# A change to a kernel

A Trainium2 kernel in raw Bass. Each change is traced through the code before it is run; then its result is given, and at the end why.

## The inputs

From the reference program:

~~~python
kernel_name = 'mk_xattn_ffn_d1_seqx_r8_8c7588'
~~~

The reference program's inputs, by name, type and shape:

~~~text
x: float32 [128, 64, 128]
ctx_1024: float32 [128, 64, 128]
L0_xattn_wq: float32 [128, 128]
L0_xattn_bq: float32 [128]
L0_xattn_wk: float32 [128, 128]
L0_xattn_bk: float32 [128]
L0_xattn_wv: float32 [128, 128]
L0_xattn_bv: float32 [128]
L0_xattn_wo: float32 [128, 128]
L0_xattn_bo: float32 [128]
L0_xattn_rel_emb: float32 [129, 8]
L0_ffn_w1s: float32 [128, 512]
L0_ffn_w2s: float32 [128, 512]
L0_ffn_w3s: float32 [512, 128]
L0_ffn_W1: float32 [8, 128, 512]
L0_ffn_W2: float32 [8, 128, 512]
L0_ffn_W3: float32 [8, 512, 128]
L0_ffn_Wg: float32 [128, 8]
~~~

## The kernel

This version passes the check below. Parts that the changes do not touch are left out, as marked.

~~~python
from contextlib import ExitStack
import concourse.bass as bass
# ... lines 3 to 8 stand in the diff
ACT = mybir.ActivationFunctionType
AX = mybir.AxisListType.X
BATCHES, SEQ, DIM = 128, 64, 128
HEADS, HEAD = 16, 8
TOKENS = BATCHES * SEQ
TILES = TOKENS // P
GROUP_TILES = 4
GTOK = GROUP_TILES * P
GB = GTOK // SEQ
GROUPS = TOKENS // GTOK
QUADS, QH = HEADS // 4, 4
MAX_REL = 64
NREL = 2 * MAX_REL
INTER = 512
IC = INTER // P
EXPERTS = 8
RTILE = 256
ROUTED_TILES = TOKENS // RTILE + EXPERTS - 1
# ... lines 27 to 37 stand in the diff
    sorted_x = nc.dram_tensor("sorted_x", [ROUTED_TILES * RTILE, DIM], F32).ap()
    sorted_y = nc.dram_tensor("sorted_y", [ROUTED_TILES * RTILE, DIM], F32).ap()
    v_groups = v_d.rearrange("(n t p) d -> n p t d", t=GROUP_TILES, p=P)
    v_keys = v_d.rearrange("(n b j) c -> n j b c", b=GB, j=SEQ)
    sorted_x_tiles = sorted_x.rearrange("(k t p) d -> k p t d", t=2, p=P)
    sorted_y_tiles = sorted_y.rearrange("(k t p) d -> k p t d", t=2, p=P)
    with ExitStack() as ctx:
        def sb(name, shape, dt=F32):
            return ctx.enter_context(nc.sbuf_tensor(name, shape, dt))
        def sem(name):
            return ctx.enter_context(nc.semaphore(name))
        ident = sb("ident", [P, P])
        ones = sb("ones", [P, 512])
        lower = sb("lower", [P, P])
        zero_row = sb("zero_row", [P, P])
        head_mask = sb("head_mask", [P, HEADS])
        quad_mask = sb("quad_mask", [P, QH])
# ... lines 55 to 60 stand in the diff
        bv_s, bo_s = sb("bv_s", [P, DIM]), sb("bo_s", [P, DIM])
        w1s_s, w2s_s = sb("w1s_s", [DIM, INTER]), sb("w2s_s", [DIM, INTER])
        w3s_s = sb("w3s_s", [P, IC, DIM])
        expert_down = sb("expert_down", [P, EXPERTS])
        tile_starts = sb("tile_starts", [P, TOKENS // RTILE])
# ... lines 66 to 72 stand in the diff
        work = sb("work", [P, 10240])
        def ring(at, n, size):
            return work[:, at:at + n * size].rearrange("p (s f) -> p s f", s=n)
        x_in, ctx_in, xn = ring(0, 4, GTOK), ring(2048, 4, GTOK), ring(4096, 2, GTOK)
        xn_t, ctx_t = ring(5120, 2, GTOK), ring(6144, 2, GTOK)
        q_out, k_out, v_out = ring(7168, 2, GTOK), ring(8192, 2, GTOK), ring(9216, 2, GTOK)
# ... lines 79 to 84 stand in the diff
        ln_rstd = sb("ln_rstd", [P, 4, GROUP_TILES])
        eps_s = sb("eps_s", [P, 1])
        wait_word = sb("wait_word", [P, 2])
        parity = sb("parity", [P, 2])
        x_in3, attn_in = ring(0, 4, GTOK), ring(2048, 4, GTOK)
        xn3_t = ring(4096, 2, GTOK)
        logits = work[:, 5120:5120 + 512].rearrange("p (t e) -> p t e", e=EXPERTS)
# ... lines 92 to 106 left out
        expert_f = sb("expert_f", [P, ROUTED_TILES])
        expert_i = sb("expert_i", [P, ROUTED_TILES], I32)
# ... lines 109 to 131 stand in the diff
        rx_hi, rx_lo = sb("rx_hi", [P, 2, RTILE], F32R), sb("rx_lo", [P, 2, RTILE], F32R)
        ps = ctx.enter_context(nc.psum_tensor("ps", [P, 8, 512], F32))
        eps_made, sums_made = sem("eps_made"), sem("sums_made")
        consts_made, idents_made = sem("consts_made"), sem("idents_made")
        weights_loaded, zeros_stored = sem("weights_loaded"), sem("zeros_stored")
# ... lines 137 to 139 left out
        in_loaded = [sem(f"in_loaded{s}") for s in range(4)]
        stats_done, mv_done, std_done, rstd_done, ln_done = (sem(n) for n in (
# ... lines 142 to 150 stand in the diff
        k_loaded = [sem(f"k_loaded{s}") for s in range(2)]
        v_loaded = [sem(f"v_loaded{s}") for s in range(2)]
        k_expanded, k_expanded_act, v_expanded = sem("k_expanded"), sem("k_expanded_act"), sem("v_expanded")
# ... lines 154 to 178 left out
        block = ctx.enter_context(nc.Block())
        def pairs(eng, step, first, last):
            with eng.Fori(0, (last - first) // 2) as m:
                for par in range(2):
                    step(m * 2 + (first + par), (first + par) % 2)
        def fours(eng, step, first, last):
            with eng.Fori(0, (last - first) // 4) as m:
                for par in range(4):
                    step(m * 4 + (first + par), (first + par) % 4)
        def early(n, depth=2):
            return isinstance(n, int) and n < depth
        def first_use(quad, n):
            return isinstance(quad, int) and early(n)
        def quads(eng, body):
            body(0)
            with eng.Fori(0, QUADS - 1) as m:
                body(m + 1)
        def round_of(n, slot, depth=2):
            return (n - slot) // depth + 1
        @block.sync
        def _(sp):
# ... lines 200 to 221 left out
            for h in range(0, HEADS, 4):
                sp.dma_start(rel_rows[:, h:h + 4, :],
                             rel_emb[1:NREL + 1, :].rearrange("r (a d) -> r a d", a=1).to_broadcast([NREL, 4, HEAD]),
                             ).then_inc(weights_loaded, 16)
# ... lines 226 to 234 stand in the diff
                if not first_use(quad, n):
                    sp.wait_ge(k_expanded, quad * GROUPS + n - 1)
                    sp.wait_ge(k_expanded_act, quad * GROUPS + n - 1)
# ... lines 238 to 278 stand in the diff
                sp.wait_ge(attn_stored[s], QUADS * (16 * GROUPS // 2))
            def load_res(n, s):
                if not early(n, 4):
                    sp.wait_ge(x2_done, n - 3)
                sp.dma_start(x_in3[:, s, :].rearrange("p (t d) -> p t d", d=DIM), x_rows[n]).then_inc(res_loaded[s], 16)
                for quad in range(QUADS):
# ... lines 285 to 304 left out
            def step(k, s):
                if isinstance(k, int) and k >= ROUTED_TILES - 2:
                    down_expert = expert_of(k)
                else:
                    sp.wait_ge(rx_turned, k + 1)
                    load_rows(k + 2, s)
                    up_expert, down_expert = expert_of(k + 2), expert_of(k)
                    sp.wait_ge(rw_lo_made, k * 2 + 2)
                    load_up(up_expert, s)
                if not early(k):
                    sp.wait_ge(r_down_made, k - 1)
                load_down(down_expert, s)
                if not early(k):
                    store_tile(k - 2, s)
# ... lines 319 to 334 left out
        def _(pool):
            pool.memset(wg_s[:, :], 0.0)
            pool.memset(zero_row[:, :], 0.0).then_inc(consts_made, 1)
            pool.memset(ident[:, :], 0.0).then_inc(idents_made, 1)
            pool.memset(ones[:, :], 1.0).then_inc(idents_made, 1)
# ... lines 340 to 345 left out
            pool.affine_select(out=head_mask[:, :], in_=ones[:, 0:HEADS], compare_op=ALU.is_ge, fill=0.0,
                               base=0, pattern=[[-HEAD, HEADS]], channel_multiplier=1).then_inc(idents_made, 1)
            pool.wait_ge(idents_made, 6)
            pool.affine_select(out=head_mask[:, :], in_=head_mask[:, :], compare_op=ALU.is_ge, fill=0.0,
                               base=HEAD - 1, pattern=[[HEAD, HEADS]], channel_multiplier=-1).then_inc(idents_made, 1)
            pool.iota(expert_down[:, :], pattern=[[-1, EXPERTS]], base=EXPERTS, channel_multiplier=0,
                      allow_small_or_imprecise_dtypes=True).then_inc(idents_made, 1)
            pool.iota(tile_starts[:, :], pattern=[[RTILE, TOKENS // RTILE]], base=0, channel_multiplier=0,
# ... lines 354 to 370 stand in the diff
                if not early(g):
                    pool.wait_ge(attended, g - 1)
                for pair in range(2):
                    last = pool.tensor_tensor(v_exp[:, s, :, pair, :], v_g[:, s, :, :],
                                              sum_heads[:, pair:pair + 1, :].to_broadcast([P, GB, 32]), ALU.mult)
                last.then_inc(v_expanded, 1)
            def attend_quad(quad):
                def step(n, s):
                    pick_q(quad * GROUPS + n + 1, n + 1, 1 - s)
                    expand_v(quad * GROUPS + n, s)
                pick_q(quad * GROUPS, 0, 0)
                step(0, 0)
                step(1, 1)
                pairs(pool, step, 2, GROUPS - 2)
                step(GROUPS - 2, 0)
                expand_v(quad * GROUPS + GROUPS - 1, 1)
            quads(pool, attend_quad)
            def stage3(n, j):
                s = j % 2
                pool.wait_ge(res_loaded[j], round_of(n, j, 4) * (16 + 16 * QUADS))
# ... lines 391 to 400 left out
            pool.wait_ge(zeros_stored, 32)
# ... lines 402 to 406 left out
            for s in range(2):
                pool.wait_ge(ry_stored[s], 16 * ((ROUTED_TILES + 1 - s) // 2))
            for n in range(GROUPS):
# ... lines 410 to 412 left out
                for t in range(GROUP_TILES):
                    tt = n * GROUP_TILES + t
                    pool.indirect_dma_start(
                        out=y_in[:, s, t * DIM:(t + 1) * DIM], out_offset=None, in_=sorted_y,
                        in_offset=bass.IndirectOffsetOnAxis(ap=row_i[:, tt:tt + 1], axis=0)).then_inc(y_gathered[s], 16)
        @block.scalar
        def _(act):
# ... lines 420 to 423 left out
            def copy_in(n, s):
                act.wait_ge(in_transposed, n + 1)
                if not early(n):
# ... lines 427 to 440 stand in the diff
                act.wait_ge(v_copied, n + 1)
                act.dma_start(v_groups[n], v_out[:, s, :].rearrange("p (t d) -> p t d", d=DIM)).then_inc(kv_stored[s], 16)
            def step(n, j, last=False):
                if not last:
# ... lines 445 to 453 stand in the diff
                step(n, n)
# ... lines 455 to 463 stand in the diff
            def copy_prob_t(quad, n, s):
                act.wait_ge(prob_turned, quad * GROUPS + n + 1)
                if not first_use(quad, n):
                    act.wait_ge(attended, quad * GROUPS + n - 1)
                act.activation(prob_t[:, s, :].rearrange("p (r t) -> p r t", r=2), ps[:, 4:6, :],
                               ACT.Identity).then_inc(prob_t_copied, 1)
            def expand_k(quad, n, s):
                act.wait_ge(k_loaded[s], (quad * (GROUPS // 2) + round_of(n, s)) * 16)
                if not first_use(quad, n):
                    act.wait_ge(scored, quad * GROUPS + n - 1)
                out = k_exp[:, s, :].rearrange("p (b r j h) -> p b r j h", r=2, j=SEQ, h=2)
                for h in range(2, QH):
                    last = act.activation(out[:, :, h // 2, :, h % 2],
                                          k_g[:, s, :].rearrange("p (b j) -> p b j", j=SEQ), ACT.Identity,
                                          scale=quad_mask[:, h:h + 1])
                last.then_inc(k_expanded_act, 1)
            def attend_quad(quad):
# ... lines 481 to 487 stand in the diff
                    act.activation(
                        pos_t[:, k // (SEQ // 4), :].rearrange("p (b i) -> p i b", i=SEQ)[:, i:i + 4, :],
                        ps[:, k % 4, :].rearrange("p (i b) -> p i b", i=4), ACT.Identity).then_inc(pos_copied_act, 1)
                    if k == 0 and follows:
                        exp(quad - 1, GROUPS - 1, 1)
                    if k == 10 and follows:
                        copy_prob_t(quad - 1, GROUPS - 1, 1)
                    if k == 16:
                        expand_k(quad, 0, 0)
                    if k == 22:
                        expand_k(quad, 1, 1)
                exp(quad, 0, 0)
                expand_k(quad, 2, 0)
                def step(n, s):
                    copy_prob_t(quad, n - 2, s)
                    exp(quad, n - 1, 1 - s)
                    expand_k(quad, n + 1, 1 - s)
                step(2, 0)
                step(3, 1)
                pairs(act, step, 4, GROUPS - 2)
                step(GROUPS - 2, 0)
                copy_prob_t(quad, GROUPS - 3, 1)
                exp(quad, GROUPS - 2, 0)
# ... lines 511 to 515 left out
            for s in range(2):
                act.wait_ge(attn_stored[s], QUADS * (16 * GROUPS // 2))
            for m, w in enumerate((w1s_s, w2s_s)):
                act.activation(up_parts[:, m, 0, :], w[:, :], ACT.Identity).then_inc(w_hi_made, 1)
            def turned(n, s):
# ... lines 521 to 524 left out
                act.activation(xn3_t[:, s, :], ps[:, 2 + s, :], ACT.Identity).then_inc(xn3_t_copied, 1)
            def keep_xn(n, s):
                act.wait_ge(ln2, n + 1)
                act.activation(xn2[:, bass.ds(n * GTOK, GTOK)], xn3[:, s, :], ACT.Identity).then_inc(xn3_kept, 1)
            def step(n, j, last=False):
                if not last:
                    deviation(n + 1, (j + 1) % 4, mv2, std2)
                keep_xn(n, j % 2)
                turned(n, j % 2)
# ... lines 534 to 548 left out
            def high_w(k, s, m):
                act.wait_ge(up_loaded[s], round_of(k, s) * 32)
                if not early(k):
                    act.wait_ge(r_up_made, (k - 1) * IC)
                act.activation(r_up_parts[:, s, m, 0, :], (rw1, rw2)[m][:, s, :], ACT.Identity).then_inc(rw_hi_made, 1)
            def high_rx(k, s):
# ... lines 555 to 557 left out
                act.activation(rx_hi[:, s, :], ps[:, 6, 0:RTILE], ACT.Identity).then_inc(rx_hi_made, 1)
# ... lines 559 to 579 left out
        def _(pe):
            pe.wait_ge(qkv_weights_loaded, 16 * N_QKV_WEIGHTS)
            pe.wait_ge(idents_made, 7)
            def turn_in(n, j):
                s = j % 2
                pe.wait_ge(ctx_loaded[j], round_of(n, j, 4) * 16)
# ... lines 586 to 593 left out
            def project(n, s):
                pe.wait_ge(xn_t_copied, n + 1)
                pe.wait_ge(ctx_t_copied, n + 1)
                if not early(n, 1):
                    pe.wait_ge(q_copied, n)
                    pe.wait_ge(k_copied, n)
                    pe.wait_ge(v_copied, n)
                pe.matmul(ps[:, 2, :], wq_s[:, :], xn_t[:, s, :], start=True, stop=True).then_inc(q_projected, 1)
                pe.matmul(ps[:, 3, :], wk_s[:, :], ctx_t[:, s, :], start=True, stop=True).then_inc(k_projected, 1)
                for t in range(GROUP_TILES):
                    last = pe.matmul(ps[:, 4, t * P:(t + 1) * P], ctx_t[:, s, t * P:(t + 1) * P], wv_s[:, :],
                                     start=True, stop=True)
                last.then_inc(v_projected, 1)
            turn_in(0, 0)
            def step(n, j):
                turn_in(n + 1, (j + 1) % 4)
                project(n, j % 2)
            for n in range(4):
                step(n, n)
            fours(pe, step, 4, GROUPS - 4)
            for n in range(GROUPS - 4, GROUPS - 1):
                step(n, n % 4)
# ... lines 616 to 622 stand in the diff
            def score(quad, n, s):
                g = quad * GROUPS + n
                pe.wait_ge(pos_loaded[s], (quad * (GROUPS // 2) + round_of(n, s)) * 16)
                pe.wait_ge(q_picked, g + 1)
                pe.wait_ge(k_expanded, g + 1)
                pe.wait_ge(k_expanded_act, g + 1)
                if not early(n):
# ... lines 630 to 652 left out
            def attend(quad, n, s):
                g = quad * GROUPS + n
                pe.wait_ge(prob_t_copied, g + 1)
                pe.wait_ge(v_expanded, g + 1)
                if not first_use(quad, n):
                    pe.wait_ge(normed, g - 1)
                for b2 in range(2):
                    for pair in range(2):
                        for b4 in range(4):
                            b = 2 * b4 + b2
                            pe.matmul(ps[32 * b4:32 * b4 + 32, 6 + s, 64 * b2:64 * b2 + 64], v_exp[:, s, b, pair, :],
                                      prob_t[:, s, pair * GTOK + b * SEQ:pair * GTOK + (b + 1) * SEQ],
                                      start=(pair == 0), stop=(pair == 1), tile_position=(0, 32 * b4))
                for pair in range(2):
                    for b4 in range(4):
                        at = pair * GTOK + b4 * 2 * SEQ
                        last = pe.matmul(ps[32 * b4:32 * b4 + 32, 6 + s, P:2 * P], sum_heads[:, pair, :],
                                         prob_t[:, s, at:at + 2 * SEQ], start=(pair == 0), stop=(pair == 1),
                                         tile_position=(0, 32 * b4))
# ... lines 672 to 678 stand in the diff
                        pe.wait_ge(copied, quad * (POS_BANKS // 2) + ((k - 4) // 2 + 1))
                    elif follows and k % 2 == 0:
                        pe.wait_ge(shifted, quad * GROUPS - 1 + k // 2)
# ... lines 682 to 690 stand in the diff
                if follows:
                    attend(quad - 1, GROUPS - 2, 0)
                    attend(quad - 1, GROUPS - 1, 1)
                pe.wait_ge(pos_copied_act, quad * (POS_BANKS // 2) + POS_BANKS // 2)
                pe.wait_ge(pos_copied_dve, quad * (POS_BANKS // 2) + POS_BANKS // 2)
                score(quad, 0, 0)
                score(quad, 1, 1)
                turn_prob(quad, 0, 0)
                def step(n, s):
                    score(quad, n, s)
                    turn_prob(quad, n - 1, 1 - s)
                    attend(quad, n - 2, s)
                step(2, 0)
                step(3, 1)
                pairs(pe, step, 4, GROUPS)
# ... lines 706 to 709 left out
            pe.wait_ge(normed, QUADS * GROUPS)
            pe.wait_ge(zeros_stored, 32)
            def project_out(n, j):
                s = j % 2
                pe.wait_ge(res_loaded[j], round_of(n, j, 4) * (16 + 16 * QUADS))
# ... lines 715 to 735 left out
            def step(n, j):
                project_out(n, j)
                if not early(n, 2):
                    turn_xn(n - 2, j % 2)
                if not early(n, 3):
                    make_logits(n - 3, (j + 1) % 2)
# ... lines 742 to 751 left out
            pe.matmul(ps[:, 7, 0:EXPERTS], ones[:, 0:P], count[:, :], start=True, stop=True).then_inc(ranked, 1)
# ... lines 753 to 781 left out
            def turn_tile(k, s):
                pe.wait_ge(rx_loaded[s], round_of(k, s) * 16)
# ... lines 784 to 800 left out
            def r_down(k, s, ts=(0, 1)):
                if ts[0] == 0:
                    pe.wait_ge(down_loaded[s], round_of(k, s) * 16)
# ... lines 804 to 817 left out
            def step(k, s, last=False):
                r_up(k, s, (0, 1))
                r_down(k - 1, 1 - s, (0,))
                if not last:
                    turn_tile(k + 1, 1 - s)
                r_up(k, s, (2, 3))
                r_down(k - 1, 1 - s, (1,))
# ... lines 825 to 828 left out
            pe.wait_ge(ry_copied, ROUTED_TILES)
# ... lines 830 to 834 left out
        def _(dve):
# ... lines 836 to 841 left out
            for h in range(QH):
                dve.tensor_scalar(sum_heads[:, h // 2, HEAD * h:HEAD * h + HEAD], ones[:, 0:HEAD], parity[:, h % 2:h % 2 + 1],
                                  None, ALU.mult).then_inc(sums_made, 1)
# ... lines 845 to 863 left out
            def stats_in(n, j):
                dve.wait_ge(in_loaded[j], round_of(n, j, 4) * 16)
                statistics(n, j, lambda t: x_in[:, j, t * DIM:(t + 1) * DIM], stats_done, mv_done)
            def norm_in(n, j):
                if not early(n):
# ... lines 869 to 874 stand in the diff
                    dve.wait_ge(kv_stored[s], round_of(n, s) * 32 - 32)
                dve.tensor_tensor(v_out[:, s, :].rearrange("p (t d) -> p t d", d=DIM),
                                  ps[:, 4, :].rearrange("p (t d) -> p t d", d=DIM),
                                  bv_s[:, :].rearrange("p (a d) -> p a d", a=1).to_broadcast([P, GROUP_TILES, DIM]),
                                  ALU.add).then_inc(v_copied, 1)
            def step(n, j, ahead=True):
                inverse(n, j, std_done, rstd_done)
                norm_in(n, j)
                if not early(n):
# ... lines 884 to 889 stand in the diff
            for n in range(4):
                step(n, n)
# ... lines 892 to 902 stand in the diff
                    dve.wait_ge(scored, quad * GROUPS + n - 1)
                out = k_exp[:, s, :].rearrange("p (b r j h) -> p b r j h", r=2, j=SEQ, h=2)
                for h in range(2):
                    last = dve.tensor_scalar(out[:, :, h // 2, :, h % 2], k_g[:, s, :].rearrange("p (b j) -> p b j", j=SEQ),
                                             quad_mask[:, h:h + 1], None, ALU.mult)
                last.then_inc(k_expanded, 1)
            def shift(quad, n, s):
# ... lines 910 to 912 left out
                dve.tensor_reduce(row_max[:, s, :, :], scores.rearrange("p r j h -> p r h j"), AX, ALU.max).then_inc(maxed, 1)
# ... lines 914 to 916 left out
                dve.tensor_tensor(prob[:, s, :].rearrange("p (r j h) -> p r j h", j=SEQ, h=2), scores,
                                  row_max[:, s, :, :].rearrange("p r (a h) -> p r a h", a=1).to_broadcast(
                                      [P, GROUP_TILES * 2, SEQ, 2]), ALU.subtract).then_inc(shifted, 1)
            def norm(quad, n, s):
                g = quad * GROUPS + n
                dve.wait_ge(attended, g + 1)
                dve.reciprocal(den_r[:, s, :], ps[:, 6 + s, P:2 * P]).then_inc(den_inverted, 1)
                dve.wait_ge(den_inverted, g + 1)
                if not first_use(quad, n):
                    dve.wait_ge(attn_stored[s], (quad * (GROUPS // 2) + round_of(n, s)) * 16 - 16)
                dve.tensor_tensor(attn_o[:, s, :], ps[:, 6 + s, 0:P], den_r[:, s, :], ALU.mult).then_inc(normed, 1)
            def attend_quad(quad):
# ... lines 929 to 942 stand in the diff
                    dve.tensor_copy(
                        pos_t[:, k // (SEQ // 4), :].rearrange("p (b i) -> p i b", i=SEQ)[:, i:i + 4, :],
                        ps[:, k % 4, :].rearrange("p (i b) -> p i b", i=4)).then_inc(pos_copied_dve, 1)
                    if k == 3 and follows:
                        norm(quad - 1, GROUPS - 3, 1)
                    if k == 15:
                        expand_k(quad, 0, 0)
                    if k == 21:
                        expand_k(quad, 1, 1)
                if follows:
                    norm(quad - 1, GROUPS - 2, 0)
                    norm(quad - 1, GROUPS - 1, 1)
                shift(quad, 0, 0)
                expand_k(quad, 2, 0)
                shift(quad, 1, 1)
                def step(n, s):
                    expand_k(quad, n, s)
                    shift(quad, n - 1, 1 - s)
                    norm(quad, n - 3, 1 - s)
                step(3, 1)
                pairs(dve, step, 4, GROUPS)
# ... lines 964 to 967 left out
            for m, w in enumerate((w1s_s, w2s_s)):
                dve.wait_ge(w_hi_made, m + 1)
                dve.tensor_tensor(up_parts[:, m, 1, :], w[:, :], up_parts[:, m, 0, :].bitcast(F32),
                                  ALU.subtract).then_inc(w_lo_made, 1)
            def residual(n, j):
# ... lines 973 to 975 left out
                dve.tensor_tensor(acc[:, bass.ds(n * GTOK, GTOK)], ps[:, s, :], xb[:, s, :], ALU.add).then_inc(x2_done, 1)
# ... lines 977 to 989 left out
            def step(n, j, ahead=True):
                inverse(n, j, std2, rstd2)
                norm2(n, j)
                if not early(n, 3):
                    keep_logits(n - 3, (j + 1) % 2)
                if ahead:
                    residual(n + 2, (j + 2) % 4)
# ... lines 997 to 1048 left out
            def split_x(n, s):
                rows = xn2_t[:, bass.ds(n * GTOK, GTOK)]
                if not early(n):
                    dve.wait_ge(up_made, (n - 1) * IC)
                dve.tensor_copy(x_hi[:, s, :], rows).then_inc(x_hi_made, 1)
                dve.wait_ge(x_hi_made, n + 1)
                dve.tensor_tensor(x_lo[:, s, :], rows, x_hi[:, s, :].bitcast(F32), ALU.subtract).then_inc(x_lo_made, 1)
            def hidden(n, s, last=False):
                for c in range(IC):
# ... lines 1058 to 1061 left out
                    dve.tensor_tensor(hidden_t[:, s, c * GTOK:(c + 1) * GTOK], ps[:, 2 + c % 2, :], gate[:, c % 2, :],
                                      ALU.mult).then_inc(hidden_made, 1)
                if not last:
                    split_x(n + 1, 1 - s)
            def add_shared(n, s):
                dve.wait_ge(down_made, n + 1)
                rows = acc[:, bass.ds(n * GTOK, GTOK)]
                dve.tensor_tensor(rows, ps[:, 4 + s, :], rows, ALU.add).then_inc(added, 1)
# ... lines 1070 to 1073 left out
            def step(n, s):
                hidden(n, s)
                add_shared(n - 1, 1 - s)
            pairs(dve, step, 2, FRONT)
            add_shared(FRONT - 1, 1)
            def low_w(k, s, m):
                dve.wait_ge(rw_hi_made, k * 2 + (m + 1))
                dve.tensor_tensor(r_up_parts[:, s, m, 1, :], (rw1, rw2)[m][:, s, :],
                                  r_up_parts[:, s, m, 0, :].bitcast(F32), ALU.subtract).then_inc(rw_lo_made, 1)
            def low_rx(k, s):
                dve.wait_ge(rx_hi_made, k + 1)
                dve.tensor_tensor(rx_lo[:, s, :], ps[:, 6, 0:RTILE], rx_hi[:, s, :].bitcast(F32),
                                  ALU.subtract).then_inc(rx_lo_made, 1)
            def r_hidden(k, s):
                for c in range(IC):
# ... lines 1089 to 1092 left out
                    dve.tensor_tensor(rhidden_t[:, s, c * RTILE:(c + 1) * RTILE], ps[:, 2 + c % 2, 0:RTILE],
                                      gate[:, c % 2, 0:RTILE], ALU.mult).then_inc(r_hidden_made, 1)
# ... lines 1095 to 1099 left out
            def copy_y(k, s):
                dve.wait_ge(r_down_made, k + 1)
                if not early(k):
                    dve.wait_ge(ry_stored[s], round_of(k, s) * 16 - 16)
                dve.tensor_copy(ry[:, s, :], ps[:, 4, 0:RTILE]).then_inc(ry_copied, 1)
            def step(k, s):
                r_hidden(k, s)
                copy_y(k - 1, 1 - s)
# ... lines 1108 to 1118 left out
            def add_routed(n, s):
                dve.wait_ge(added, n + 1)
                dve.wait_ge(y_gathered[s], round_of(n, s) * (16 * GROUP_TILES))
                rows = acc[:, bass.ds(n * GTOK, GTOK)]
                dve.tensor_tensor(rows, rows, y_in[:, s, :], ALU.add).then_inc(summed, 1)
            def step(n, s, last=False):
                hidden(n, s, last)
                add_shared(n - 1, 1 - s)
                for k in range(2):
                    add_routed(n * 2 - (2 * FRONT + 2 - k), k)
# ... lines 1129 to 1151 left out
    for i, (shape, dtype) in enumerate(_OUTS):
# ... lines 1153 to 1158 left out
~~~

## The check

Each version is built for the chip and then run in the instruction-level simulator with its race detector on. The run must end, and the outputs must be finite and agree with the reference within bounds. A version can fail by a data race, a semaphore race, a deadlock, NaN or inf, wrong values, a read of memory that it has not written, or a refusal by the build. The simulator fills memory that was never written with NaN and refuses most reads of bytes that still belong to an earlier tile. The race detector takes semaphore waits and drains, with what follows from them, as order. Queue order serves between TensorE's matmuls and transposes, except in the row-tile case below; on another engine it does not order a compute instruction's write after an earlier compute instruction's read, whatever the distance. It also counts as data races, when nothing orders them, two engines on one PSUM bank and 32-partition quadrant, reads included; two matmuls from different row tiles of one tiling mode into one bank and quadrant; and two Pool instructions in which different Q7 cores both read or both write the same 16 partitions, the cores being counted from each operand's start partition. A wait on an engine's compute instruction covers its earlier compute instructions. Most reads of SBUF or PSUM bytes last written under another tensor's name are refused, padding included.

## Change 1, to the kernel above

~~~diff
--- before.py
+++ after.py
@@ -3,6 +3,7 @@
 from concourse import mybir
 P = 128
 F32 = mybir.dt.float32
+BF16 = mybir.dt.bfloat16
 F32R = mybir.dt.float32r
 I32 = mybir.dt.int32
 ALU = mybir.AluOpType
@@ -27,11 +28,16 @@
 EPS = 1e-5
 SCALE = float(HEAD) ** -0.5
 POS_BANKS = 2 * SEQ // 4
+REL_PARTS = ((1, 0, 2, 1), (0, 1, 0, 2))
+Q_PARTS = ((1, 2, 1, 2), (0, 0, 1, 0))
+QF = QH * HEAD
+CHUNKS = GROUPS // 4
 FRONT = GROUPS // 2
 def xattn_moe(nc, x, ctx_1024, wq, bq, wk, bk, wv, bv, wo, bo, rel_emb, w1s, w2s, w3s, W1, W2, W3, Wg, out):
     x_rows = x.rearrange("b s d -> (b s) d").rearrange("(n t p) d -> n p t d", t=GROUP_TILES, p=P)
     ctx_rows = ctx_1024.rearrange("b s d -> (b s) d").rearrange("(n t p) d -> n p t d", t=GROUP_TILES, p=P)
     out_rows = out.rearrange("b s d -> (b s) d").rearrange("(n t p) d -> n p t d", t=GROUP_TILES, p=P)
+    q_parts_d = nc.dram_tensor("q_parts_scratch", [DIM, 3, TOKENS], BF16).ap()
     k_d = nc.dram_tensor("k_scratch", [DIM, TOKENS], F32).ap()
     v_d = nc.dram_tensor("v_scratch", [TOKENS, DIM], F32).ap()
     attn_d = nc.dram_tensor("attn_scratch", [QUADS, GROUPS, P, 2 * SEQ], F32).ap()
@@ -55,6 +61,10 @@
         sum_heads = sb("sum_heads", [P, 2, 32])
         rel_rows = sb("rel_rows", [P, HEADS, HEAD])
         rel_t = sb("rel_t", [P, NREL])
+        rel_rest = sb("rel_rest", [P, NREL])
+        rel_parts = sb("rel_parts", [P, 3, NREL], BF16)
+        rel_stacks = sb("rel_stacks", [P, 2, NREL], BF16)
+        head_of_quad = sb("head_of_quad", [P, QH])
         wq_s, wk_s, wv_s, wo_s = (sb(n, [DIM, DIM]) for n in ("wq_s", "wk_s", "wv_s", "wo_s"))
         wg_s = sb("wg_s", [DIM, P])
         bq_s, bk_s = sb("bq_s", [DIM, 1]), sb("bk_s", [DIM, 1])
@@ -66,7 +76,7 @@
         tile_numbers = sb("tile_numbers", [P, ROUTED_TILES])
         big = sb("big", [P, 3 * TOKENS])
         pos_t = big[:, 0:2 * TOKENS].rearrange("p (r t) -> p r t", r=2)
-        q_pos = big[:, 2 * TOKENS:3 * TOKENS].rearrange("p (i b) -> p i b", i=SEQ)
+        q_all = big[:, 2 * TOKENS:3 * TOKENS]
         acc = big[:, 0:TOKENS]
         xn2 = big[:, TOKENS:2 * TOKENS]
         xn2_t = big[:, 2 * TOKENS:3 * TOKENS]
@@ -79,6 +89,9 @@
         k_exp = ring(0, 2, 4 * GTOK)
         prob = ring(4096, 2, 2 * GTOK)
         prob_t = ring(6144, 2, 2 * GTOK)
+        v_exp = work[:, 8192:9216].rearrange("p (s b r c) -> p s b r c", s=2, b=GB, r=2)
+        v_g = work[:, 9216:9728].rearrange("p (s b c) -> p s b c", s=2, b=GB)
+        den_r, attn_o = ring(9728, 2, 2 * SEQ), ring(9984, 2, 2 * SEQ)
         ln_stats = sb("ln_stats", [P, 4, GROUP_TILES, 6])
         ln_mv = sb("ln_mv", [P, 4, GROUP_TILES, 2])
         ln_std = sb("ln_std", [P, 4, GROUP_TILES])
@@ -109,23 +122,26 @@
         gate = ring(0, 2, GTOK)
         hidden_t = ring(1024, 2, IC * GTOK)
         rhidden_t = ring(5120, 2, IC * RTILE)
+        with ExitStack() as attention:
+            q_stack_0 = attention.enter_context(nc.sbuf_tensor("q_stack_0", [P, TOKENS], BF16))
         rx = sb("rx", [P, 2, RTILE])
         ry = sb("ry", [P, 2, RTILE])
         rw1, rw2, rw3 = (sb(n, [P, 2, INTER]) for n in ("rw1", "rw2", "rw3"))
         xb, xn3 = rw2, rw1
         y_in = ring(8960, 2, GTOK)
         with ExitStack() as attention:
-            def of_attention(name, shape):
-                return attention.enter_context(nc.sbuf_tensor(name, shape, F32))
-            rel_win = of_attention("rel_win", [P, 2, NREL, 2])
+            def of_attention(name, shape, dt=F32, scope=attention):
+                return scope.enter_context(nc.sbuf_tensor(name, shape, dt))
+            q_stack_1 = of_attention("q_stack_1", [P, TOKENS], BF16)
+            q_stacks = [q_stack_0, q_stack_1]
+            rel_wins = [of_attention(f"rel_win_{a}", [P, 2, NREL, 2], BF16) for a in range(2)]
+            with ExitStack() as projection:
+                q_parts = of_attention("q_parts", [P, 4, 3, GTOK], BF16, projection)
+                q_rest = of_attention("q_rest", [P, 2, GTOK], F32, projection)
             pos_g = of_attention("pos_g", [P, 2, 2, GTOK])
             q_g = of_attention("q_g", [P, 2, GTOK])
             k_g = of_attention("k_g", [P, 2, GTOK])
-            v_g = of_attention("v_g", [P, 2, GB, 32])
-            v_exp = of_attention("v_exp", [P, 2, GB, 2, 32])
             row_max = of_attention("row_max", [P, 2, GROUP_TILES * 2, 2])
-            den_r = of_attention("den_r", [P, 2, 2 * SEQ])
-            attn_o = of_attention("attn_o", [P, 2, 2 * SEQ])
         r_up_parts = sb("r_up_parts", [P, 2, 2, 2, INTER], F32R)
         up_parts = sb("up_parts", [P, 2, 2, INTER], F32R)
         x_hi, x_lo = sb("x_hi", [P, 2, GTOK], F32R), sb("x_lo", [P, 2, GTOK], F32R)
@@ -142,9 +158,12 @@
             "stats_done", "mv_done", "std_done", "rstd_done", "ln_done"))
         in_transposed, xn_t_copied, ctx_t_copied = sem("in_transposed"), sem("xn_t_copied"), sem("ctx_t_copied")
         q_projected, k_projected, v_projected = sem("q_projected"), sem("k_projected"), sem("v_projected")
-        q_copied, k_copied, v_copied, q_turned = sem("q_copied"), sem("k_copied"), sem("v_copied"), sem("q_turned")
+        q_copied, k_copied, v_copied, q_kept = sem("q_copied"), sem("k_copied"), sem("v_copied"), sem("q_kept")
+        part1_made, rest_made, part2_made, part3_made = (sem(n) for n in ("part1_made", "rest_made", "part2_made", "part3_made"))
+        parts_stored = [sem(f"parts_stored{s}") for s in range(4)]
+        stacks_loaded, rel_step, windows_made = sem("stacks_loaded"), sem("rel_step"), sem("windows_made")
         kv_stored = [sem(f"kv_stored{s}") for s in range(2)]
-        window_made, pos_made = sem("window_made"), sem("pos_made")
+        mask_made, pos_made = sem("mask_made"), sem("pos_made")
         pos_copied_act, pos_copied_dve = sem("pos_copied_act"), sem("pos_copied_dve")
         pos_loaded = [sem(f"pos_loaded{s}") for s in range(2)]
         q_picked = sem("q_picked")
@@ -226,9 +245,25 @@
             fours(sp, load_in, 4, GROUPS)
             sp.wait_ge(consts_made, 1)
             sp.dma_start(wg_s[:, 0:EXPERTS], Wg).then_inc(zeros_stored, 16)
-            sp.dma_start(sorted_x.rearrange("(t p) d -> p t d", p=P),
-                         zero_row[:, :].rearrange("p (a d) -> p a d", a=1).to_broadcast([P, 2 * ROUTED_TILES, P]),
-                         ).then_inc(zeros_stored, 16)
+            def load_stack(quad, a, block, at, size):
+                sp.dma_start(q_stacks[a][QF * block:QF * block + QF, at:at + size],
+                             q_parts_d[bass.ds(quad * QF, QF), Q_PARTS[a][block], at:at + size]).then_inc(stacks_loaded, 16)
+            for chunk in range(CHUNKS - 1):
+                for s in range(4):
+                    sp.wait_ge(parts_stored[s], 16 * (chunk + 1))
+                for a in range(2):
+                    for block in range(4):
+                        load_stack(0, a, block, chunk * (TOKENS // CHUNKS), TOKENS // CHUNKS)
+            for part, made in enumerate((part1_made, part2_made, part3_made)):
+                sp.wait_ge(made, GROUPS)
+                for a in range(2):
+                    for block in range(4):
+                        if Q_PARTS[a][block] == part:
+                            sp.dma_start(q_stacks[a][QF * block:QF * block + QF, TOKENS - 4 * GTOK:TOKENS].rearrange(
+                                "c (g t) -> c g t", g=4), q_parts[0:QF, :, part, :]).then_inc(stacks_loaded, 16)
+            sp.wait_ge(stacks_loaded, 16 * 8 * CHUNKS)
+            for s in range(4):
+                sp.wait_ge(parts_stored[s], 16 * (GROUPS // 4))
             for s in range(2):
                 sp.wait_ge(kv_stored[s], 32 * GROUPS // 2)
             def load_k(quad, n, s):
@@ -238,41 +273,58 @@
                 sp.dma_start(k_g[:, s, :], k_d[:, bass.ds(n * GTOK, GTOK)]).then_inc(k_loaded[s], 16)
             def load_pos(n, s):
                 sp.dma_start(pos_g[:, s, :, :], pos_t[:, :, bass.ds(n * GTOK, GTOK)]).then_inc(pos_loaded[s], 16)
-            def load_v(quad, n, s):
-                if not first_use(quad, n):
-                    sp.wait_ge(v_expanded, quad * GROUPS + n - 1)
+            def load_v(n, s, first_feature):
                 for hp in range(2):
                     sp.dma_start(v_g[hp:P:2, s, :, :],
-                                 v_keys[n][:, :, bass.ds(quad * 32, 32)]).then_inc(v_loaded[s], 16)
+                                 v_keys[n][:, :, bass.ds(first_feature, QF)]).then_inc(v_loaded[s], 16)
             def store_attn(quad, n, s):
                 sp.wait_ge(normed, quad * GROUPS + n + 1)
                 sp.dma_start(attn_d[quad, n], attn_o[:, s, :]).then_inc(attn_stored[s], 16)
-            def attend_quad(quad):
+            def first_groups(quad):
                 follows = not isinstance(quad, int)
                 for n in range(2):
+                    if follows:
+                        sp.wait_ge(v_expanded, quad * GROUPS + n - 1)
                     load_k(quad, n, n)
-                    load_v(quad, n, n)
+                    load_v(n, n, quad * QF)
                     if follows:
                         store_attn(quad - 1, GROUPS - 4 + n, n)
                 sp.wait_ge(pos_copied_act, quad * (POS_BANKS // 2) + POS_BANKS // 2)
                 sp.wait_ge(pos_copied_dve, quad * (POS_BANKS // 2) + POS_BANKS // 2)
                 for n in range(2):
                     load_pos(n, n)
-                for n in (2, 3):
+                for n in range(2):
+                    if follows:
+                        store_attn(quad - 1, GROUPS - 2 + n, n)
+            def other_groups(quad, next_stacks):
+                for n in range(2, 6):
+                    s = n % 2
                     sp.wait_ge(scored, quad * GROUPS + n - 1)
-                    load_k(quad, n, n - 2)
-                    if follows:
-                        store_attn(quad - 1, GROUPS - 4 + n, n - 2)
-                    load_pos(n, n - 2)
-                    load_v(quad, n, n - 2)
+                    load_k(quad, n, s)
+                    load_pos(n, s)
+                    sp.wait_ge(v_expanded, quad * GROUPS + n - 1)
+                    load_v(n, s, quad * QF)
+                    if n >= 4:
+                        store_attn(quad, n - 4, s)
+                    for block in range(2):
+                        if next_stacks:
+                            load_stack(quad + 1, n % 2, 2 * (n // 4) + block, 0, TOKENS)
                 def step(n, s):
                     sp.wait_ge(scored, quad * GROUPS + n - 1)
                     load_k(quad, n, s)
                     load_pos(n, s)
-                    load_v(quad, n, s)
+                    sp.wait_ge(v_expanded, quad * GROUPS + n - 1)
+                    load_v(n, s, quad * QF)
                     store_attn(quad, n - 4, s)
-                pairs(sp, step, 4, GROUPS)
-            quads(sp, attend_quad)
+                pairs(sp, step, 6, GROUPS)
+            first_groups(0)
+            sp.dma_start(sorted_x.rearrange("(t p) d -> p t d", p=P),
+                         zero_row[:, :].rearrange("p (a d) -> p a d", a=1).to_broadcast([P, 2 * ROUTED_TILES, P]),
+                         ).then_inc(zeros_stored, 16)
+            with sp.Fori(0, QUADS - 1) as m:
+                other_groups(m, True)
+                first_groups(m + 1)
+            other_groups(QUADS - 1, False)
             for n in range(GROUPS - 4, GROUPS):
                 store_attn(QUADS - 1, n, n % 2)
             for s in range(2):
@@ -354,17 +406,30 @@
                       allow_small_or_imprecise_dtypes=True).then_inc(idents_made, 1)
             pool.iota(tile_numbers[:, :], pattern=[[1, ROUTED_TILES]], base=0, channel_multiplier=0,
                       allow_small_or_imprecise_dtypes=True).then_inc(idents_made, 1)
-            def turn_q(n, s):
-                pool.wait_ge(q_copied, n + 1)
-                pool.tensor_copy(q_pos[:, :, bass.ds(n * GB, GB)].rearrange("p i b -> p b i"),
-                                 q_out[:, s, :].rearrange("p (b i) -> p b i", i=SEQ)).then_inc(q_turned, 1)
-            pairs(pool, turn_q, 0, GROUPS)
+            def part(n, s, j):
+                pool.wait_ge(part1_made, n + 1)
+                if not early(n):
+                    pool.wait_ge(part3_made, n - 1)
+                pool.tensor_tensor(q_rest[:, s, :], q_out[:, s, :], q_parts[:, j, 0, :], ALU.subtract).then_inc(rest_made, 1)
+            def third_part(n, s, j):
+                pool.wait_ge(part2_made, n + 1)
+                pool.tensor_tensor(q_parts[:, j, 2, :], q_rest[:, s, :], q_parts[:, j, 1, :], ALU.subtract).then_inc(part3_made, 1)
+            def step(n, j):
+                part(n, j % 2, j)
+                if not early(n, 1):
+                    third_part(n - 1, (j + 1) % 2, (j + 3) % 4)
+            for n in range(4):
+                step(n, n)
+            fours(pool, step, 4, GROUPS)
+            third_part(GROUPS - 1, 1, 3)
             def pick_q(g, n, s):
                 if not early(g):
                     pool.wait_ge(scored, g - 1)
-                q = q_pos[:, :, bass.ds(n * GB, GB)].rearrange("p i b -> p b i")
-                pool.tensor_tensor(q_g[:, s, :].rearrange("p (b i) -> p b i", i=SEQ), q,
-                                   ones[:, 0:GTOK].rearrange("p (b i) -> p b i", i=SEQ), ALU.mult).then_inc(q_picked, 1)
+                pool.tensor_tensor(q_g[:, s, :], q_all[:, bass.ds(n * GTOK, GTOK)], ones[:, :], ALU.mult).then_inc(q_picked, 1)
+            pool.wait_ge(q_kept, GROUPS)
+            pool.wait_ge(stacks_loaded, 16 * 8 * CHUNKS)
+            for s in range(4):
+                pool.wait_ge(parts_stored[s], 16 * (GROUPS // 4))
             pool.wait_ge(sums_made, 5)
             def expand_v(g, s):
                 pool.wait_ge(v_loaded[s], (g - s) * 16 + 32)
@@ -427,14 +492,25 @@
                     act.wait_ge(v_projected, n - 1)
                 act.activation(xn_t[:, s, :], ps[:, 0, :], ACT.Identity).then_inc(xn_t_copied, 1)
                 act.activation(ctx_t[:, s, :], ps[:, 1, :], ACT.Identity).then_inc(ctx_t_copied, 1)
-            def project(n, s):
+            def project(n, s, j):
                 if not early(n):
                     act.wait_ge(kv_stored[s], round_of(n, s) * 32 - 32)
-                    act.wait_ge(q_turned, n - 1)
+                    act.wait_ge(q_kept, n - 1)
+                    act.wait_ge(rest_made, n - 1)
                 act.wait_ge(q_projected, n + 1)
                 act.activation(q_out[:, s, :], ps[:, 2, :], ACT.Identity, bias=bq_s[:, 0:1]).then_inc(q_copied, 1)
                 act.wait_ge(k_projected, n + 1)
                 act.activation(k_out[:, s, :], ps[:, 3, :], ACT.Identity, bias=bk_s[:, 0:1]).then_inc(k_copied, 1)
+                act.wait_ge(q_copied, n + 1)
+                if not early(n, 4):
+                    act.wait_ge(parts_stored[j], round_of(n, j, 4) * 16 - 16)
+                act.activation(q_parts[:, j, 0, :], q_out[:, s, :], ACT.Identity).then_inc(part1_made, 1)
+            def second_part(n, s, j):
+                act.wait_ge(rest_made, n + 1)
+                act.activation(q_parts[:, j, 1, :], q_rest[:, s, :], ACT.Identity).then_inc(part2_made, 1)
+            def store_parts(n, j):
+                act.wait_ge(part3_made, n + 1)
+                act.dma_start(q_parts_d[:, :, bass.ds(n * GTOK, GTOK)], q_parts[:, j, :, :]).then_inc(parts_stored[j], 16)
             def store_kv(n, s):
                 act.wait_ge(k_copied, n + 1)
                 act.dma_start(k_d[:, bass.ds(n * GTOK, GTOK)], k_out[:, s, :]).then_inc(kv_stored[s], 16)
@@ -445,9 +521,12 @@
                     deviation(n + 1, (j + 1) % 4, mv_done, std_done)
                 copy_in(n, j % 2)
                 if not early(n, 1):
-                    project(n - 1, (j + 1) % 2)
+                    project(n - 1, (j + 1) % 2, (j + 3) % 4)
                 if not early(n, 2):
+                    second_part(n - 2, j % 2, (j + 2) % 4)
                     store_kv(n - 2, j % 2)
+                if not early(n, 3):
+                    store_parts(n - 3, (j + 1) % 4)
             act.wait_ge(eps_made, 1)
             deviation(0, 0, mv_done, std_done)
             for n in range(4):
@@ -455,9 +534,14 @@
             fours(act, step, 4, GROUPS - 4)
             for n in range(GROUPS - 4, GROUPS):
                 step(n, n % 4, last=n == GROUPS - 1)
-            project(GROUPS - 1, 1)
+            project(GROUPS - 1, 1, 3)
+            second_part(GROUPS - 2, 0, 2)
             store_kv(GROUPS - 2, 0)
+            store_parts(GROUPS - 3, 1)
+            second_part(GROUPS - 1, 1, 3)
             store_kv(GROUPS - 1, 1)
+            store_parts(GROUPS - 2, 2)
+            store_parts(GROUPS - 1, 3)
             def exp(quad, n, s):
                 act.wait_ge(shifted, quad * GROUPS + n + 1)
                 act.activation(prob[:, s, :], prob[:, s, :], ACT.Exp, scale=SCALE).then_inc(exped, 1)
@@ -481,7 +565,7 @@
                 follows = not isinstance(quad, int)
                 if follows:
                     copy_prob_t(quad - 1, GROUPS - 2, 0)
-                act.wait_ge(window_made, quad + 1)
+                act.wait_ge(mask_made, quad + 1)
                 for k in range(0, POS_BANKS, 2):
                     act.wait_ge(pos_made, quad * POS_BANKS + (k + 1))
                     i = 4 * (k % (SEQ // 4))
@@ -616,7 +700,6 @@
             project(GROUPS - 1, 1)
             pe.wait_ge(weights_loaded, 16 * N_WEIGHTS)
             pe.transpose(ps[:, 7, 0:P], rel_rows[:, :, :].rearrange("p h d -> p (h d)"), ident[:, :]).then_inc(rel_transposed, 1)
-            pe.wait_ge(q_turned, GROUPS)
             pe.wait_ge(sums_made, 5)
             pe.wait_ge(v_copied, GROUPS)
             pe.wait_ge(k_copied, GROUPS)
@@ -672,7 +755,8 @@
                 last.then_inc(attended, 1)
             def attend_quad(quad):
                 follows = not isinstance(quad, int)
-                pe.wait_ge(window_made, quad + 1)
+                pe.wait_ge(windows_made, 1)
+                pe.wait_ge(stacks_loaded, quad * (16 * 8) + 16 * 8 * CHUNKS)
                 for k in range(POS_BANKS):
                     if k >= 4:
                         copied = pos_copied_act if k % 2 == 0 else pos_copied_dve
@@ -682,9 +766,11 @@
                     pair, i0 = k // (SEQ // 4), 4 * (k % (SEQ // 4))
                     for i in range(i0, i0 + 4):
                         lo = MAX_REL - 1 - i
-                        last = pe.matmul(ps[:, k % 4, (i - i0) * P:(i - i0 + 1) * P],
-                                         rel_win[:, pair, lo:lo + SEQ, :].rearrange("p j h -> p (j h)"), q_pos[:, i, :],
-                                         start=True, stop=True)
+                        for a in range(2):
+                            last = pe.matmul(ps[:, k % 4, (i - i0) * P:(i - i0 + 1) * P],
+                                             rel_wins[a][:, pair, lo:lo + SEQ, :].rearrange("p j h -> p (j h)"),
+                                             q_stacks[a][:, :].rearrange("p (b i) -> p i b", i=SEQ)[:, i, :],
+                                             start=(a == 0), stop=(a == 1))
                     last.then_inc(pos_made, 1)
                     if k == 7 and follows:
                         turn_prob(quad - 1, GROUPS - 1, 1)
@@ -869,6 +955,9 @@
                     dve.wait_ge(in_transposed, n - 1)
                 normalize(n, j, lambda t: x_in[:, j, t * DIM:(t + 1) * DIM],
                           lambda t: xn[:, j % 2, t * DIM:(t + 1) * DIM], rstd_done, ln_done)
+            def keep_q(n, s):
+                dve.wait_ge(q_copied, n + 1)
+                dve.tensor_copy(q_all[:, bass.ds(n * GTOK, GTOK)], q_out[:, s, :]).then_inc(q_kept, 1)
             def copy_v(n, s):
                 dve.wait_ge(v_projected, n + 1)
                 if not early(n):
@@ -884,6 +973,8 @@
                     copy_v(n - 2, j % 2)
                 if ahead:
                     stats_in(n + 2, (j + 2) % 4)
+                if not early(n):
+                    keep_q(n - 2, j % 2)
             stats_in(0, 0)
             stats_in(1, 1)
             dve.wait_ge(qkv_weights_loaded, 16 * N_QKV_WEIGHTS)
@@ -892,11 +983,32 @@
             fours(dve, step, 4, GROUPS - 4)
             for n in range(GROUPS - 4, GROUPS):
                 step(n, n % 4, ahead=n < GROUPS - 2)
-            copy_v(GROUPS - 2, 0)
-            copy_v(GROUPS - 1, 1)
+            for n in range(GROUPS - 2, GROUPS):
+                copy_v(n, n % 2)
+                keep_q(n, n % 2)
             dve.wait_ge(rel_transposed, 1)
             dve.tensor_copy(rel_t[:, :], ps[:, 7, 0:NREL]).then_inc(rel_copied, 1)
             dve.wait_ge(rel_copied, 1)
+            dve.tensor_reduce(head_of_quad[:, :], head_mask[:, :].rearrange("p (q h) -> p h q", h=QH), AX, ALU.add)
+            dve.tensor_copy(rel_parts[:, 0, :], rel_t[:, :]).then_inc(rel_step, 1)
+            dve.wait_ge(rel_step, 1)
+            dve.tensor_tensor(rel_rest[:, :], rel_t[:, :], rel_parts[:, 0, :], ALU.subtract).then_inc(rel_step, 1)
+            dve.wait_ge(rel_step, 2)
+            dve.tensor_copy(rel_parts[:, 1, :], rel_rest[:, :]).then_inc(rel_step, 1)
+            dve.wait_ge(rel_step, 3)
+            dve.tensor_tensor(rel_parts[:, 2, :], rel_rest[:, :], rel_parts[:, 1, :], ALU.subtract).then_inc(rel_step, 1)
+            dve.wait_ge(rel_step, 4)
+            for a in range(2):
+                for block in range(4):
+                    rows = slice(QF * block, QF * block + QF)
+                    last = dve.tensor_copy(rel_stacks[rows, a, :], rel_parts[rows, REL_PARTS[a][block], :])
+            last.then_inc(rel_step, 1)
+            dve.wait_ge(rel_step, 5)
+            for a in range(2):
+                for h in range(QH):
+                    last = dve.tensor_scalar(rel_wins[a][:, h // 2, :, h % 2], rel_stacks[:, a, :], head_of_quad[:, h:h + 1],
+                                             None, ALU.mult)
+            last.then_inc(windows_made, 1)
             def expand_k(quad, n, s):
                 dve.wait_ge(k_loaded[s], (quad * (GROUPS // 2) + round_of(n, s)) * 16)
                 if not first_use(quad, n):
@@ -929,14 +1041,11 @@
                 follows = not isinstance(quad, int)
                 if follows:
                     dve.wait_ge(k_expanded_act, quad * GROUPS)
-                    dve.wait_ge(pos_made, quad * POS_BANKS)
-                dve.tensor_copy(quad_mask[:, :], head_mask[:, bass.ds(quad * QH, QH)])
-                for h in range(QH):
-                    last = dve.tensor_scalar(rel_win[:, h // 2, :, h % 2], rel_t[:, :], head_mask[:, bass.ds(quad * QH + h, 1)],
-                                             None, ALU.mult)
-                last.then_inc(window_made, 1)
+                dve.tensor_copy(quad_mask[:, :], head_mask[:, bass.ds(quad * QH, QH)]).then_inc(mask_made, 1)
                 if follows:
                     shift(quad - 1, GROUPS - 1, 1)
+                else:
+                    dve.wait_ge(mask_made, 1)
                 for k in range(1, POS_BANKS, 2):
                     dve.wait_ge(pos_made, quad * POS_BANKS + (k + 1))
                     i = 4 * (k % (SEQ // 4))
~~~

### Trace

1. Hunks in order.
 - Constants: BF16, REL_PARTS, Q_PARTS, QF=32, CHUNKS=4 (GROUPS=16). DRAM q_parts_d [128,3,8192] bf16.
 - New SBUF: rel_rest, rel_parts, rel_stacks, head_of_quad. q_pos becomes q_all. v_exp, v_g, den_r, attn_o move to work[8192:10240].
 - q_stack_0 is scoped under rx..rw3. q_stack_1, rel_wins, then q_parts and q_rest are scoped under pos_g, q_g, k_g.
 - Semaphores: q_kept, part1/rest/part2/part3, parts_stored[4], stacks_loaded, rel_step, windows_made, mask_made. q_turned and window_made go.
 - SP: stack loads, split first_groups/other_groups, zero store moved. Pool: splitting instead of turn_q. ACT: parts and stores. PE: two bf16 matmuls per position. DVE: keep_q, window building, mask.

2. Space. q_stack_0 takes 8192·2 = 16384 B; rx 2048 + ry 2048 + 3·4096 also make 16384, so nothing grows there. The attention scope holds 16384 + 2048 + 16384 (pos_g 8192, q_g 4096, k_g 4096) + 128, about 34 KiB, below the 36 KiB of r_up_parts, up_parts, x_hi/lo and rx_hi/lo laid over it. New permanent bytes: 512+768+512+16, under 2 KiB. The remaining total cannot be formed, since declarations are left out.

3. work[8192:10240]: v_exp is 2·8·2·32 = 1024 floats, v_g 512, den_r 256, attn_o 256; the end is exactly 10240. prob_t ends at 8192. Do they hit k_out and v_out while those are being stored? SP waits `kv_stored[s], 32 * GROUPS // 2` before the first load_v, Pool's v_exp write waits v_loaded, and norm waits attended, which follows v_expanded. Ordered.

4. q_parts (12 KiB) lies over pos_g and q_g; q_rest over k_g. SP loads k_g only after `stacks_loaded, 16 * 8 * CHUNKS` and all parts_stored. Pool's q_g write has the same two waits, plus `q_kept, GROUPS`. Readers of q_rest finish before part3_made, hence before parts_stored. Closed.

5. Split pipeline, slots. project(2) overwrites q_out slot 0. Readers of group 0: keep_q (q_kept ≥ 1), Pool's part (rest_made ≥ 1), and ACT's own part1 read. ACT's queue gives no order for that last one, but rest_made followed `part1_made, n + 1`, so it is covered. project(4) writes q_parts slot 0 after parts_stored[0] ≥ 16. In the first loop trip project(3) is symbolic: round 1, threshold 0, harmless. Pool's part(2) waits part3_made ≥ 1, which covers both its own and ACT's read of q_rest slot 0. Pool's write of part 2 follows ACT's store wait through part2_made.

6. Does that pipeline cycle? ACT step n: project(n-1) needs part(n-3) and keep_q(n-3). Pool's step n-3 needs second_part(n-5) beforehand, issued in ACT step n-3. DVE's keep_q(n-3) is in its step n-1, needing deviation(n-1) from ACT step n-2. second_part(n-2) needs Pool step n-2's first half, behind second_part(n-4). store_parts(n-3) needs third_part(n-3) in Pool step n-2, after second_part(n-3) in ACT step n-1. Tail: 14, 15 and the closing `third_part(GROUPS - 1, 1, 3)` match ACT's order. No cycle.

7. stacks_loaded counts: three chunks of 8 DMAs, then eight direct ones, 32·16 = 512 = 16·8·4. The direct ones copy slots 0..3, groups 12..15, to columns TOKENS-2048 onward, after part1/2/3_made ≥ 16. Chunks 0..2 wait parts_stored[s] ≥ 16·(chunk+1); could a later store fill that count early? The next store on a slot is issued only after ACT saw the earlier one complete. In the loop n=2..5 gives blocks 0,1 for stacks 0,1, then blocks 2,3: eight loads, 128 more, and PE waits 512+128·quad. They are issued after `scored ≥ quad*GROUPS+1`, behind that quad's position matmuls on PE, so no overwrite under a read and no ambiguous count.

8. Values. The pairs are 1·1, 0·2, 2·1, 1·2 and 0·0, 1·0, 0·1, 2·0; only the 2·2 term is dropped, so near fp32. rel_t rows repeat every 8 partitions, so copying 32-row blocks in place keeps the feature. head_of_quad sums head_mask over q, giving (p//8)%4 == h, right for every block and quad. `"p (b i) -> p i b"` picks token b·64+i, matching pos_t's columns.

9. Position matmuls: bf16 operands in SBUF, 128×128 fp32 outputs. Two accumulate per region, adjacent. The Trainium skill's PSUM page says a first matmul clears the bank's bits but not data; the next i starts only after the former group ended, so no sum is lost. Bank waits on pos_copied and shifted stand. For quad 0, windows_made follows DVE's read of bank 7, while k_copied and v_copied remain.

10. DVE windows: rel_step 1..5 separates each dependent operation, and the wait on 5 also covers head_of_quad's earlier write. head_mask is complete: PE waited idents_made 7 before rel_transposed. Block copies start at partitions 0, 32, 64, 96 on both sides, each with one tensor input. Legal.

11. The removed `pos_made, quad * POS_BANKS` wait: does DVE's quad_mask rewrite race with its own expand_k reads? expand_k(15) is followed by norm(12), whose `dve.wait_ge(den_inverted, g + 1)` waits on a later DVE instruction, thus covering the read. ACT's reads are covered by k_expanded_act. The new mask is seen by DVE in quad 0 through the mask_made wait; later quads run norm(quad-1,13) at k==3, again waiting den_inverted, before expand_k at k==15.

12. SP order. first_groups(quad+1) stores 12 and 13 before waiting for positions; norm(13) sits at k==3 and needs no later SP work. Stores 14 and 15 follow load_pos; their attends come after PE's position loop and norms 14 and 15 need only stores 12 and 13. At n=4, normed for group 0 needs loads 2 and 3, already issued. v_expanded thresholds need attended of earlier groups only. The moved zero store still brings zeros_stored to 32 before later users.

13. After attention, rw1/rw2 as xn3/xb and the split buffers are rewritten only behind attn_stored waits, after all PE reads of the stacks. The rx and rw loads are partly left out.

14. No fault is found. The riskiest access is k_g/q_g/pos_g over q_parts, closed by the paired stacks_loaded and parts_stored waits. The unseen space total leaves a residual risk. A pass is the forecast.

Verdict before the run: it passes the check (chance of passing: 80 in 100).

### Result

The version passed the check.

## Why change 1 passed

A near version failed with a data race:

~~~text
RaceCondition: Single-core race (core 0)
WRITE(pos_g) without proper synchronization with prior op READ(q_parts) that updates parts_stored2 to 64, but this WRITE only waited on parts_stored2 >= 48. Both are SDMA packets (numbered per (queue, engine) ring, over the whole run, in the order their producers registered them): prior is packets on HWDGE queue of Activation (qActDynamicHW) engines 0,1,2,3,4,5,6,7,8,9,10,11,12,13,14,15 (#46 on engine 0); current is packets on HWDGE queue of SP (qSPDynamicHW) engines 0,1,2,3,4,5,6,7,8,9,10,11,12,13,14,15 (#87 on engine 0): different DMA queues, and nothing but a waited semaphore orders packets [cut]
[cut]
~~~

From that version to this one:

~~~diff
--- before.py
+++ after.py
@@ -263,4 +263,6 @@
                                 "c (g t) -> c g t", g=4), q_parts[0:QF, :, part, :]).then_inc(stacks_loaded, 16)
             sp.wait_ge(stacks_loaded, 16 * 8 * CHUNKS)
+            for s in range(4):
+                sp.wait_ge(parts_stored[s], 16 * (GROUPS // 4))
             for s in range(2):
                 sp.wait_ge(kv_stored[s], 32 * GROUPS // 2)
~~~

The place most easily broken is the reuse of `q_parts`. It holds 4·3·512·2 = 12288 bytes per partition, and once the `projection` scope closes, `pos_g` (8192) and `q_g` (4096) take the same bytes. ACT's `store_parts` DMAs for groups 12 to 15, one per slot, are among its last readers. SP's own direct stack loads also read it, but `stacks_loaded` counts only SP's stack loads, not ACT's stores.

The lines that keep its `pos_g` part right are in SP: `for s in range(4):` with `sp.wait_ge(parts_stored[s], 16 * (GROUPS // 4))`, that is 64 per slot, before any `load_pos`. Without them SP's strongest wait on these semaphores is the last chunk's `16 * (chunk + 1)`, which is 48.

The near version's message says exactly that: the write of `pos_g` "only waited on parts_stored2 >= 48" while the read of `q_parts` brings it to 64. Slot 2 covers bytes 6144 to 9216, partly under `pos_g`; the read is the store of group 14.

The deciding rule comes from the message, "nothing but a waited semaphore orders packets" on different DMA queues. The Trainium skill's DMA page agrees: the completion semaphore is the ordering an author has. By the code the same wait also orders the later `load_stack` reads of `q_parts_d` after those stores; no message shows that pair (not run).

On a chip. No chip run of this version is shown, and a pass in the simulator leaves that open.

The trace in hindsight. No step that the forecast rests on is false; step 14 only lists `k_g` loosely as over `q_parts`, since by step 4 it lies over `q_rest`. Step 4 decided it: it placed `q_parts` under `pos_g` and `q_g`, and rested the reuse on both `stacks_loaded` and the full `parts_stored` count. Step 7 counted `stacks_loaded` as 32·16 = 512, and step 14 named this access as the riskiest. Step 4 spoke of SP's write to `k_g`; the pair in the near version is `pos_g`, which in this version stands behind the same two waits.

The pass settles the space doubt of step 2, whose total could not be formed, and, for the simulator only, step 13's partly left-out `rx` and `rw` loads.

To carry over. When a buffer's bytes are reused in a later scope, list every DMA that reads it and check that the next writer is ordered after each one's full final count, by its own wait or by a chain of waits; here a semaphore counting other readers (`stacks_loaded`), or an earlier round's count, does not cover the last store.
